# A change to a kernel

A Trainium2 kernel in Tile for eight cores. Each change is traced through the code before it is run; then its result is given, and at the end why.

## The inputs

From the reference program:

~~~python
kernel_name = 'mk_conv_preact_d2_conv_nchw192_b24503'
~~~

The reference program's inputs, by name, type and shape, before any split over the cores:

~~~text
x: bfloat16 [8, 192, 64, 64]
L0_conv_w1: bfloat16 [24, 192]
L0_conv_b1: bfloat16 [24]
L0_conv_a1: bfloat16 [1]
L0_conv_w2: bfloat16 [24, 192]
L0_conv_b2: bfloat16 [24]
L0_conv_a2: bfloat16 [1]
L0_conv_wa: bfloat16 [192, 192]
L0_conv_ba: bfloat16 [192]
L0_conv_aa: bfloat16 [1]
L1_conv_m0: bfloat16 [192, 3, 1]
L1_conv_m1: bfloat16 [192, 3, 3]
L1_conv_m2: bfloat16 [192, 3, 3]
L1_conv_m3: bfloat16 [192, 1, 3]
L1_conv_b0: bfloat16 [192, 3, 1]
L1_conv_b1: bfloat16 [192, 3, 1]
L1_conv_b2: bfloat16 [192, 3, 1]
L1_conv_b3: bfloat16 [192, 1, 1]
L1_conv_f0: bfloat16 [192, 3, 1]
L1_conv_f1: bfloat16 [192, 3, 1]
L1_conv_f2: bfloat16 [192, 3, 1]
~~~

## The kernel

This version passes the check below. Parts that the changes do not touch are left out, as marked.

~~~python
from contextlib import ExitStack
import ml_dtypes
import numpy as np
import concourse.bass as bass
from concourse import mybir
BF = mybir.dt.bfloat16
F = mybir.dt.float32
I32 = mybir.dt.int32
AF = mybir.ActivationFunctionType
ALU = mybir.AluOpType
# ... lines 11 to 19 stand in the diff
def _chan(t, r):
    c = r % 42
    if t < 4:
        return 42 * t + c
    if t < 8:
        return 168 + 6 * (t - 4) + c % 6
    return 168 + c if c < 24 else None
SEL = []
for _t in range(NSET):
    for _h in range(2):
        if any(_chan(_t, r) is not None and _chan(_t, r) // 96 == _h for r in range(42)):
            SEL.append((_t, _h))
def _consts():
    p96 = np.arange(96)
    g96 = (p96[:, None] // 6 == p96[None, :] // 6).astype(np.float32) / (6.0 * 4096)
    r = np.arange(126)
    mask = (r[:, None] % 42 == np.arange(42)[None, :]).astype(np.float32)
    big = np.zeros((128, 128 + 96 + 128 + 42 + 4), np.float32)
    big[:, 0:128] = np.eye(128, dtype=np.float32)
    big[:96, 128:224] = g96
    q = np.arange(128)
    krow = (q % 64 >= 32) & (q % 64 < 56)
    big[:, 224:352] = (krow[:, None] & krow[None, :] & (q[:, None] % 64 == q[None, :] % 64)) / 4096.0
    big[:126, 352:394] = mask
    for i in range(4):
        big[:, 394 + i] = (q // 32 == i) & (q % 32 < 24)
    sel = np.zeros((96, len(SEL), 126), np.float32)
    for n, (t, h) in enumerate(SEL):
        for rr in range(126):
# ... lines 49 to 55 stand in the diff
    out = outs[0]
    v, s, g, te, sy = nc.vector, nc.scalar, nc.gpsimd, nc.tensor, nc.sync
    big, sel = _consts()
    cdram = nc.inline_tensor(big, name="ktable")
# ... lines 60 to 66 stand in the diff
        C = cp.tile([128, big.shape[1]], F, name="C")
        SL = cp.tile([96, len(SEL), 126], F, name="SL")
        identb = cp.tile([128, 128], BF, name="identb")
        selb = cp.tile([128, 4], BF, name="selb")
        XR = cp.tile([126, 4, 4096], BF, name="XR")
        XS = cp.tile([126, 5, 512], BF, name="XS")
        x2pack = cp.tile([126, NPACK, 512], BF, name="x2pack")
        RW = cp.tile([126, NSET, 16], F, name="RW")
        WX = cp.tile([128, 2, NSET, 126], BF, name="WX")
# ... lines 76 to 82 stand in the diff
        ident = C[:, 0:128]
        g96 = C[:96, 128:224]
        kmean = C[:, 224:352]
        mask42 = C[:126, 352:394]
        with ExitStack() as att:
            ap = att.enter_context(tc.sbuf_pool(name="att", bufs=1))
            X = ap.tile([97, 2, 4096], BF, name="X")
            Q = ap.tile([128, 4096], BF, name="Q")
            K = ap.tile([128, 4096], BF, name="K")
            V = ap.tile([128, 32, 193], BF, name="V")
            xh = x.rearrange("(h p) n -> p h n", p=96)
# ... lines 94 to 100 left out
            for k in range(4):
                eng = sy if k % 2 == 0 else s
                eng.dma_start(out=X[0:96, :, k * 1024 : (k + 1) * 1024], in_=xh[:, :, k * 1024 : (k + 1) * 1024])
            sy.dma_start(out=wan[:], in_=ins["L0_conv_wa"].rearrange("(h p) c -> p h c", p=96))
            sy.dma_start(out=C[:], in_=cdram[:, :])
            sy.dma_start(out=w1n[0:24, :], in_=ins["L0_conv_w1"][:, :])
            sy.dma_start(out=w1n[32:56, :], in_=ins["L0_conv_w2"][:, :])
            sy.dma_start(out=X[96:97, :, :].rearrange("p a b -> p (a b)"), in_=odram[:, :])
            sy.dma_start(out=bar[96:97, 0:24], in_=ins["L0_conv_b1"][:].unsqueeze(0))
            sy.dma_start(out=bar[96:97, 32:56], in_=ins["L0_conv_b2"][:].unsqueeze(0))
            sy.dma_start(out=bar[96:97, 64:256], in_=ins["L0_conv_ba"][:].unsqueeze(0))
            for i in range(4):
                a = ins["L0_conv_" + ("a1", "a2")[i % 2]]
                g.dma_start(out=al[32 * i : 32 * i + 32, 0:1], in_=a[:].unsqueeze(0).to_broadcast([32, 1]))
            g.dma_start(out=al[:, 1:2], in_=ins["L0_conv_aa"][:].unsqueeze(0).to_broadcast([128, 1]))
            R = ap.tile([96, 2, 43], BF, name="R")
            col = 0
            with nc.allow_non_contiguous_dma(reason="small parameter rows"):
                for nm, wd in (("m0", 3), ("m1", 9), ("m2", 9), ("m3", 3), ("f0", 3), ("f1", 3), ("f2", 3), ("b0", 3), ("b1", 3), ("b2", 3), ("b3", 1)):
                    g.dma_start(out=R[:, :, col : col + wd], in_=ins["L1_conv_" + nm].rearrange("(h p) a b -> p h (a b)", p=96))
                    col += wd
            g.dma_start(out=SL[:].rearrange("p a b -> p (a b)"), in_=sdram[:, :])
            st1 = ap.tile([96, 2, 6, 6], F, name="st1")
# ... lines 124 to 149 stand in the diff
                    te.transpose(pt[:, 0:64], w1n[:, 96 * h : 96 * h + 96], identb[:64, :64])
# ... lines 151 to 188 stand in the diff
                        for h in range(2):
                            for c in range(2):
                                o0 = 2048 * c + 1024 * i + 512 * b
                                te.matmul(pq[64 * c : 64 * c + 64, b, :], W[:, h, 0:64], X[:, h, o0 : o0 + 512], start=h == 0, stop=h == 1, skip_group_check=True)
                    src = pq[:].rearrange("p a b -> p (a b)")
# ... lines 194 to 202 stand in the diff
                for hf in range(2):
# ... lines 204 to 247 stand in the diff
                with ExitStack() as sl:
                    lp = sl.enter_context(tc.sbuf_pool(name="slow", bufs=1))
                    lq = sl.enter_context(tc.psum_pool(name="slowp", bufs=1))
                    Qs = lp.tile([128, 4096], BF, name="Qs")
                    mcol = lp.tile([128, 32], F, name="mcol")
                    hb = lp.tile([128, 2, 32], BF, name="hb")
                    hr = lp.tile([32, 2, 128], BF, name="hr")
                    v.tensor_scalar(out=Qs[:], in0=Q[:], scalar1=C[:, 394:395], scalar2=None, op0=ALU.mult)
                    with tc.For_i(0, 32) as i:
                        m2 = lp.tile([128, 2], F, name="m2")
                        for hf in range(2):
                            ps = lq.tile([128, 4, 512], F, name="ps", tag=f"ps{hf}")
                            for b in range(4):
                                te.matmul(ps[:, b, :], Qs[:, bass.ds(i * 128, 128)], K[:, 2048 * hf + 512 * b : 2048 * hf + 512 * b + 512], start=True, stop=True)
                            v.tensor_reduce(out=m2[:, hf : hf + 1], in_=ps[:], axis=AX.XY, op=ALU.max)
                        v.tensor_reduce(out=mcol[:, bass.ds(i, 1)], in_=m2[:], axis=AX.X, op=ALU.max, negate=True)
                    v.tensor_copy(out=hb[:, 0, :], in_=mcol[:])
                    v.tensor_tensor(out=hb[:, 1, :], in0=mcol[:], in1=hb[:, 0, :], op=ALU.subtract)
                    for n in range(2):
                        pt = lq.tile([32, 128], BF, name="pt", tag="ps0")
                        te.transpose(pt[:], hb[:, n, :], identb[:])
                        v.tensor_copy(out=hr[:, n, :], in_=pt[:])
                    for a in range(4):
                        for n in range(2):
                            sy.dma_start(out=Q[32 * a + 24 + n : 32 * a + 25 + n, :].rearrange("p (a b) -> p a b", a=32), in_=hr[:, n, :])
            with ExitStack() as loop:
# ... lines 274 to 276 left out
                mb = loop.enter_context(tc.sbuf_pool(name="mb", bufs=2))
# ... lines 278 to 280 left out
                ON = {}
                def qk(b):
                    nb, m0 = b // 8, (b % 8) * 4
                    St = [sp_.tile([128, 2, 512], F, name="S", tag="S") for _ in range(2)]
                    for i in range(4):
                        te.matmul(
                            St[i // 2][:, i % 2, :],
                            K[32 * i : 32 * i + 32, 128 * (m0 + i) : 128 * (m0 + i) + 128],
                            Q[32 * i : 32 * i + 32, 512 * nb : 512 * nb + 512],
                            start=True, stop=True,
                        )
                    for i in range(2):
                        P = pbuf.tile([128, 2, 512], BF, name="P", tag="P")
                        s.activation(P[:], St[i][:], AF.Exp)
                        Pt[b, i] = P
                def pvm(b):
                    nb, m0 = b // 8, (b % 8) * 4
                    if m0 == 0:
                        acc[nb] = [accp.tile([128, 512], F, name=f"acc{i}", tag=f"acc{i}") for i in range(2)]
                        ON[nb] = mb.tile([128, 4, 192], BF, name="on")
                    for pr in range(2):
                        for i in range(4):
                            m = m0 + i
                            for n in range(2):
                                te.matmul(
                                    acc[nb][pr][:, 193 * n : 193 * n + 193],
                                    Pt[b, i // 2][:, i % 2, 256 * pr + 128 * n : 256 * pr + 128 * n + 128],
                                    V[:, m, :],
                                    start=(m == 0 and n == 0), stop=m == 31, skip_group_check=True,
                                )
                        if b % 8 == 7:
                            rec = mb.tile([128, 2], F, name="rec", tag=f"rec{pr}")
# ... lines 313 to 319 stand in the diff
                    for n in range(n0, n1):
# ... lines 321 to 332 stand in the diff
                    for j in range(3):
                        sy.dma_start(out=XR[42 * j : 42 * j + 42, :, cols], in_=x2d[0:168, cols].rearrange("(t p) n -> p t n", p=42))
                        if nb < 7:
                            r0 = 42 * j + 6 * nb
                            sy.dma_start(out=XS[r0 : r0 + 6, 0:4, :], in_=x2d[168:192, cols].rearrange("(t p) n -> p t n", p=6))
                        else:
                            sy.dma_start(out=XS[42 * j : 42 * j + 24, 4, :], in_=x2d[168:192, cols])
                TB = ap.tile([96, 2, 3, 16], F, name="TB")
                BT = ap.tile([96, 2, 10], F, name="BT")
                BH = ap.tile([96, 2, 20], BF, name="BH")
                g.memset(WX[:], 0.0)
                g.memset(W2[:], 0.0)
# ... lines 345 to 353 stand in the diff
                    r3 = ap.tile([96, 2, 3], F, name="r3")
                    r1 = ap.tile([96, 2, 1], F, name="r1")
                    s0 = sp[:, :, 0:3]
                    b0, b1, b2, b3 = bb[:, :, 0:3], bb[:, :, 3:6], bb[:, :, 6:9], bb[:, :, 9:10]
                    def tt(o_, a, b, op):
                        v.tensor_tensor(out=o_, in0=a, in1=b, op=op)
                    bc = lambda a: a.unsqueeze(1).to_broadcast([96, 3, 3])
                    bj = lambda a: a.unsqueeze(2).to_broadcast([96, 3, 3])
                    for h in range(2):
                        M1 = sp[:, h, 3:12].rearrange("p (i j) -> p i j", i=3)
                        M1t = sp[:, h, 3:12].rearrange("p (i j) -> p j i", i=3)
                        M2 = sp[:, h, 12:21].rearrange("p (i j) -> p i j", i=3)
                        M2t = sp[:, h, 12:21].rearrange("p (i j) -> p j i", i=3)
                        M3 = sp[:, h, 21:24]
                        t_, u_ = TB[:, h], tmp[:, h]
                        tt(t_[:, :, 0:3], M1t, bj(s0[:, h]), ALU.mult)
                        tt(t_[:, :, 3:6], M1t, bj(tf[:, h, 0:3]), ALU.mult)
                        v.tensor_copy(out=t_[:, :, 6:9], in_=M2t)
                        v.tensor_reduce(out=r3[:, h], in_=t_[:, :, 0:3].rearrange("p j i -> p i j"), axis=AX.X, op=ALU.add)
                        v.tensor_scalar(out=BT[:, h, 0:3], in0=r3[:, h], scalar1=-0.5, scalar2=None, op0=ALU.mult)
                        v.tensor_scalar(out=BT[:, h, 3:6], in0=r3[:, h], scalar1=0.5, scalar2=None, op0=ALU.mult)
                        tt(u_, M1, bc(b0[:, h]), ALU.mult)
                        v.tensor_reduce(out=r3[:, h], in_=u_, axis=AX.X, op=ALU.add)
                        tt(t_[:, :, 14], r3[:, h], b1[:, h], ALU.add)
                        tt(u_, M2, bc(t_[:, :, 14]), ALU.mult)
# ... lines 379 to 401 left out
                def biases():
                    T = sp_.tile([20, 2, 1024], BF, name="TB2", tag="S")
# ... lines 404 to 409 left out
                    with nc.allow_non_contiguous_dma(reason="small bias rows"):
                        for k in range(10):
                            if k < 6:
                                dst, c0 = WX[126:128, k // 3], 42 * (k % 3)
                            elif k < 9:
                                dst, c0 = W2[126:128], 42 * (k - 6)
                            else:
                                dst, c0 = W3[126:128, 0], 84
# ... lines 418 to 424 left out
                def weights():
                    mk = mask42.unsqueeze(1).to_broadcast([126, NSET, 42])
                    col = lambda c: RW[:, :, c : c + 1].to_broadcast([126, NSET, 42])
                    for i in range(3):
                        c0 = 42 * i
                        for sd in range(2):
                            g.tensor_tensor(out=WX[0:126, sd, :, c0 : c0 + 42], in0=mk, in1=col(i), op=ALU.mult)
                        g.tensor_tensor(out=W1[:, :, c0 : c0 + 42], in0=mk, in1=col(3 + i), op=ALU.mult)
                        g.tensor_tensor(out=W2[0:126, :, c0 : c0 + 42], in0=mk, in1=col(6 + i), op=ALU.mult)
                    for i in range(2):
                        g.tensor_tensor(out=W3[0:126, i, :, 84:126], in0=mk, in1=col(9 + i), op=ALU.mult)
                with tc.manual_schedule(engines={ENG.PE, ENG.Activation}):
                    LAG = 1
                    for b in range(nbatch + LAG):
# ... lines 439 to 442 left out
                            pvm(d)
                            if d >= 8 and d % 8 == 1:
                                tr(d // 8 - 1)
                                spread(d // 8 - 1)
                        if b == 4:
                            params()
                        if b == 14:
# ... lines 450 to 495 stand in the diff
                    sy.dma_start(out=x2pack[42 * a : 42 * a + 42, p, :], in_=x2d[42 * t : 42 * t + 42, 512 * k : 512 * k + 512])
                elif t < 8:
                    c0 = 168 + 6 * (t - 4)
                    for kk in range(7):
                        r0 = 42 * a + 6 * kk
# ... lines 501 to 511 stand in the diff
                xs = XR[:, t, 512 * k : 512 * k + 512] if t < 4 else XS[:, t - 4, :]
                z = wk.tile([126, 2, 512], F, name="z", tag="z")
                for i in range(2):
                    e = v if u == 0 and i == 1 else g
                    e.tensor_scalar(out=z[:, i, :], in0=xs, scalar1=sz[:, t : t + 1], scalar2=bz[:, i, t : t + 1], op0=ALU.mult, op1=ALU.add)
                v.tensor_scalar(out=xhs[u % 3][0:126, :], in0=xs, scalar1=rs2[:, t : t + 1], scalar2=nm2[:, t : t + 1], op0=ALU.mult, op1=ALU.add)
                ZZ[u] = z
            def f1(u):
                t = UNITS[u][0]
                T0[u] = wk.tile([126, 2, 512], BF, name="T0", tag="T0")
                s.activation(T0[u][:], ZZ[u][:], AF.Tanh)
                P1[u] = p1.tile([126, 2, 512], F, name="P1", tag="P1")
                for i in range(2):
# ... lines 525 to 549 stand in the diff
                return 24 if p == NPACK - 1 else 126
            def f4a(p):
                n = rows(p)
                ps = P3[p]
                lo = wf.tile([126, 512], F, name="lo", tag="lo")
                su = wf.tile([126, 2, 512], F, name="su", tag="su")
                v.tensor_copy(out=lo[:n], in_=ps[:n, 0, :])
                v.scalar_tensor_tensor(out=su[:n, 0, :], in0=ps[:n, 1, :], scalar=-1.0, in1=lo[:n], op0=ALU.mult, op1=ALU.min)
                v.scalar_tensor_tensor(out=su[:n, 1, :], in0=lo[:n], scalar=-1.0, in1=ps[:n, 1, :], op0=ALU.mult, op1=ALU.min)
                FF[p] = su
            def f4s(p):
                n = rows(p)
                sg = wf.tile([126, 2, 512], F, name="sg", tag="sg")
                d = wf.tile([126, 512], F, name="d", tag="d")
                s.activation(sg[:n], FF[p][:n], AF.Sigmoid)
                e = v if p == NPACK - 1 else g
                e.tensor_tensor(out=d[:n], in0=sg[:n, 1, :], in1=sg[:n, 0, :], op=ALU.subtract)
                FF[p] = d
            def f4b(p):
                n = rows(p)
                d = FF[p]
# ... lines 571 to 579 stand in the diff
                        continue
# ... lines 581 to 613 stand in the diff
~~~

## The check

Each version is built for the chip and then run in the instruction-level simulator with its race detector on. The run must end, and the outputs must be finite and agree with the reference within bounds. A version can fail by a data race, a semaphore race, a deadlock, NaN or inf, wrong values, a read of memory that it has not written, or a refusal by the build. The simulator fills memory that was never written with NaN and refuses most reads of bytes that still belong to an earlier tile. Tile gives a tile its slot at its first write; tiles of one tag take their slots in the order in which the code first writes them, while other ready work may be reordered; a deadlock over slots is found when the kernel is built. The race detector takes semaphore waits and drains, with what follows from them, as order. Queue order serves between TensorE's matmuls and transposes, except in the row-tile case below; on another engine it does not order a compute instruction's write after an earlier compute instruction's read, whatever the distance. It also counts as data races, when nothing orders them, two engines on one PSUM bank and 32-partition quadrant, reads included; two matmuls from different row tiles of one tiling mode into one bank and quadrant; and two Pool instructions in which different Q7 cores both read or both write the same 16 partitions, the cores being counted from each operand's start partition. A wait on an engine's compute instruction covers its earlier compute instructions. Most reads of SBUF or PSUM bytes last written under another tensor's name are refused, padding included.

## Change 1, to the kernel above

~~~diff
--- before.py
+++ after.py
@@ -11,9 +11,10 @@
 AX = mybir.AxisListType
 ENG = mybir.EngineType
 NSET = 9
-UNITS = [(t, k) for t in range(4) for k in range(8)] + [(4 + i, 0) for i in range(4)] + [(8, 7)]
+UNITS = [(0, k) for k in range(8)] + [(4 + i, 0) for i in range(4)] + [(t, k) for t in range(1, 4) for k in range(8)] + [(8, 7)]
 NU = len(UNITS)
 NPACK = (NU + 2) // 3
+NDR = 6
 SAFE = 3600.0
 def input_shard_spec():
     return {"x": (("core_a", "core_b", "hbm"), None, None, None)}
@@ -49,7 +50,7 @@
             ch = _chan(t, rr)
             if ch is not None and ch // 96 == h:
                 gbase = (ch % 96) // 6 * 6
-                sel[gbase : gbase + 6, n, rr] = 1.0 / 6.0
+                sel[gbase : gbase + 6, n, rr] = 1.0 / (6.0 * 4096)
     return big, sel.reshape(96, -1)
 def kernel(tc, ins, outs):
     nc = tc.nc
@@ -60,7 +61,7 @@
     sdram = nc.inline_tensor(sel, name="kselect")
     odram = nc.inline_tensor(np.ones((1, 8192), dtype=ml_dtypes.bfloat16), name="kones")
     x = ins["x"].rearrange("b c h w -> (b c) (h w)")
-    outv = out.rearrange("b c h w -> b c (h w)")
+    outc = out.rearrange("b c h w -> c b (h w)")
     with ExitStack() as top:
         cp = top.enter_context(tc.sbuf_pool(name="const", bufs=1))
         dp = top.enter_context(tc.tile_pool(name="dram", bufs=1, space=bass.MemoryType.DRAM))
@@ -76,7 +77,20 @@
         W1 = cp.tile([126, NSET, 126], BF, name="W1")
         W2 = cp.tile([128, NSET, 126], BF, name="W2")
         W3 = cp.tile([128, 2, NSET, 210], BF, name="W3")
-        st2 = cp.tile([96, 2, 9, 6], F, name="st2")
+        st2 = cp.tile([96, 2, 7, 6], F, name="st2")
+        sa2 = cp.tile([96, 2, 2, 2], F, name="sa2")
+        wk = top.enter_context(tc.sbuf_pool(name="l1w", bufs=2))
+        xhs = [cp.tile([128, 512], BF, name=f"xh{i}") for i in range(3)]
+        u1s = [cp.tile([128, 2, 512], BF, name=f"u1{i}") for i in range(4)]
+        mv2 = cp.tile([96, 2, 2], F, name="mv2")
+        me2 = cp.tile([96, 2, 2], F, name="me2")
+        gm2 = cp.tile([126, NSET, 2], F, name="gm2")
+        va2 = cp.tile([126, NSET], F, name="va2")
+        rs2 = cp.tile([126, NSET], F, name="rs2")
+        nm2 = cp.tile([126, NSET], F, name="nm2")
+        sz = cp.tile([126, NSET], F, name="sz")
+        bz = cp.tile([126, 2, NSET], F, name="bz")
+        s.preload_act_table_set("natural_log_exp_and_others")
         x2d = dp.tile([192, 4096], BF, name="x2d")
         mhalf = cp.tile([128, NSET], F, name="mhalf")
         g.memset(mhalf[:], -0.5)
@@ -124,26 +138,52 @@
             mv1 = ap.tile([96, 2, 2], F, name="mv1")
             me1 = ap.tile([96, 2, 2], F, name="me1")
             sa1 = ap.tile([96, 2, 2], F, name="sa1")
-            jk = ap.tile([96, 1024], BF, name="jk")
-            for h in range(2):
-                s.activation(jk[:], X[0:96, h, 1024:2048], AF.Identity, accum_out=sa1[:, h, 0:1])
-                s.activation(jk[:], X[0:96, h, 1024:2048], AF.Square, accum_out=sa1[:, h, 1:2])
-            for n, k in enumerate((0, 1, 4, 5, 6, 7)):
-                for h in range(2):
-                    v.bn_stats(out=st1[:, h, n, :], in_=X[0:96, h, 512 * k : 512 * k + 512])
-            for h in range(2):
-                v.bn_aggr(out=mv1[:, h, :], in_=st1[:, h, :, :])
-            v.tensor_tensor(out=me1[:, :, 1], in0=mv1[:, :, 0], in1=mv1[:, :, 0], op=ALU.mult)
-            v.tensor_tensor(out=me1[:, :, 1], in0=me1[:, :, 1], in1=mv1[:, :, 1], op=ALU.add)
-            v.tensor_copy(out=me1[:, :, 0], in_=mv1[:, :, 0])
-            v.scalar_tensor_tensor(out=me1[:], in0=me1[:], scalar=3072.0, in1=sa1[:], op0=ALU.mult, op1=ALU.add)
+            alf = ap.tile([128, 2], F, name="alf")
+            gm = ap.tile([96, 2, 2], F, name="gm")
+            var1 = ap.tile([96, 2], F, name="var1")
+            rs1 = ap.tile([96, 2], F, name="rs1")
+            nmp = ap.tile([96, 2, 2, 97], BF, name="nmp")
+            nm1 = ap.tile([96, 2], F, name="nm1")
+            g.memset(nmp[:], 0.0)
+            sp = ap.tile([96, 2, 24], F, name="sp")
+            e1 = ap.tile([96, 2, 24], F, name="e1")
+            tf = ap.tile([96, 2, 9], F, name="tf")
+            bb = ap.tile([96, 2, 10], F, name="bb")
+            flag = ap.tile([1, 1], I32, name="flag")
+            g.memset(V[:, :, 192:193], 1.0)
             with ExitStack() as pro:
                 pp = pro.enter_context(tc.psum_pool(name="pro", bufs=2))
                 pb = pro.enter_context(tc.psum_pool(name="prob", bufs=3))
+                pw = pro.enter_context(tc.sbuf_pool(name="prow", bufs=1))
+                rl = pro.enter_context(tc.sbuf_pool(name="rl", bufs=3))
+                W = pw.tile([97, 2, 256], BF, name="W")
+                brow = pw.tile([97, 256], F, name="brow")
+                jk = pw.tile([96, 1024], BF, name="jk")
+                Y32 = pw.tile([128, 2048], F, name="Y32")
+                Yb = pw.tile([128, 2048], BF, name="Yb")
+                SQ = pw.tile([128, 2048], BF, name="SQ")
+                ks = pw.tile([128, 2], F, name="ks")
+                km = pw.tile([128, 1], F, name="km")
+                nmx = pw.tile([128, 2], F, name="nmx")
+                mx2 = pw.tile([1, 2], F, name="mx2")
+                pro.enter_context(tc.manual_schedule(engines={ENG.PE, ENG.Activation, ENG.DVE}))
+                for h in range(2):
+                    s.activation(jk[:], X[0:96, h, 1024:2048], AF.Identity, accum_out=sa1[:, h, 0:1])
+                    s.activation(jk[:], X[0:96, h, 1024:2048], AF.Square, accum_out=sa1[:, h, 1:2])
+                for n, k in enumerate((0, 1, 4, 5, 6, 7)):
+                    for h in range(2):
+                        v.bn_stats(out=st1[:, h, n, :], in_=X[0:96, h, 512 * k : 512 * k + 512])
+                for h in range(2):
+                    v.bn_aggr(out=mv1[:, h, :], in_=st1[:, h, :, :])
                 v.tensor_copy(out=identb[:], in_=ident)
+                v.tensor_tensor(out=me1[:, :, 1], in0=mv1[:, :, 0], in1=mv1[:, :, 0], op=ALU.mult)
+                v.tensor_copy(out=me1[:, :, 0], in_=mv1[:, :, 0])
+                v.tensor_tensor(out=me1[:, :, 1], in0=me1[:, :, 1], in1=mv1[:, :, 1], op=ALU.add)
                 v.tensor_copy(out=selb[:], in_=C[:, 394:398])
-                alf = ap.tile([128, 2], F, name="alf")
+                v.scalar_tensor_tensor(out=me1[:], in0=me1[:], scalar=3072.0, in1=sa1[:], op0=ALU.mult, op1=ALU.add)
                 v.tensor_scalar(out=alf[:], in0=al[:], scalar1=-1.0, scalar2=1.0, op0=ALU.mult, op1=ALU.add)
+                gs = pp.tile([96, 4], F, name="gs", tag="small")
+                te.matmul(gs[:], g96, me1[:].rearrange("p a b -> p (a b)"), start=True, stop=True)
                 pts = []
                 for h in range(2):
                     pt = pb.tile([96, 256], BF, name="pt", tag="big")
@@ -151,38 +191,23 @@
                     for n in range(2):
                         te.transpose(pt[:, 64 + 96 * n : 160 + 96 * n], wan[:, n, 96 * h : 96 * h + 96], identb[:96, :96])
                     pts.append(pt)
-                gs = pp.tile([96, 4], F, name="gs", tag="small")
-                te.matmul(gs[:], g96, me1[:].rearrange("p a b -> p (a b)"), start=True, stop=True)
-                gm = ap.tile([96, 2, 2], F, name="gm")
                 v.tensor_copy(out=gm[:].rearrange("p a b -> p (a b)"), in_=gs[:])
-                var1 = ap.tile([96, 2], F, name="var1")
-                rs1 = ap.tile([96, 2], F, name="rs1")
                 v.tensor_tensor(out=var1[:], in0=gm[:, :, 0], in1=gm[:, :, 0], op=ALU.mult)
+                v.tensor_scalar(out=nm1[:], in0=gm[:, :, 0], scalar1=-1.0, scalar2=None, op0=ALU.mult)
                 v.tensor_tensor(out=var1[:], in0=gm[:, :, 1], in1=var1[:], op=ALU.subtract)
+                v.tensor_copy(out=nmp[:, :, 0, 96], in_=nm1[:])
                 v.tensor_scalar(out=var1[:], in0=var1[:], scalar1=0.0, scalar2=1e-5, op0=ALU.max, op1=ALU.add)
                 g.tensor_tensor(out=rs1[:], in0=var1[:], in1=mhalf[:96, 0:2], op=ALU.pow)
-                nmp = ap.tile([96, 2, 2, 97], BF, name="nmp")
-                nm1 = ap.tile([96, 2], F, name="nm1")
-                g.memset(nmp[:], 0.0)
-                v.tensor_scalar(out=nm1[:], in0=gm[:, :, 0], scalar1=-1.0, scalar2=None, op0=ALU.mult)
-                v.tensor_copy(out=nmp[:, :, 0, 96], in_=nm1[:])
                 v.tensor_tensor(out=nmp[:, :, 1, 96], in0=nm1[:], in1=nmp[:, :, 0, 96], op=ALU.subtract)
-                W = ap.tile([97, 2, 256], BF, name="W")
                 for h in range(2):
                     v.tensor_scalar(out=W[0:96, h, :], in0=pts[h][:], scalar1=rs1[:, h : h + 1], scalar2=None, op0=ALU.mult)
                 pbv = pp.tile([97, 256], F, name="pbv", tag="small")
                 for i in range(4):
                     h, l = i // 2, i % 2
                     te.matmul(pbv[:], nmp[:, h, l, :], W[0:96, h, :], start=i == 0, stop=i == 3)
-                brow = ap.tile([97, 256], F, name="brow")
                 v.tensor_tensor(out=brow[96:97, :], in0=pbv[96:97, :], in1=bar[96:97, :], op=ALU.add)
                 v.tensor_copy(out=W[96:97, 0, :], in_=brow[96:97, :])
                 v.tensor_tensor(out=W[96:97, 1, :], in0=brow[96:97, :], in1=W[96:97, 0, :], op=ALU.subtract)
-                Y32 = ap.tile([128, 2048], F, name="Y32")
-                Yb = ap.tile([128, 2048], BF, name="Yb")
-                SQ = ap.tile([128, 2048], BF, name="SQ")
-                ks = ap.tile([128, 2], F, name="ks")
-                rl = pro.enter_context(tc.sbuf_pool(name="rl", bufs=4))
                 for i in range(2):
                     pq = pb.tile([128, 2, 512], F, name="pq", tag="big")
                     for b in range(2):
@@ -194,9 +219,33 @@
                     r = rl.tile([128, 1024], F, name="r", tag="r")
                     s.activation(r[:], src, AF.Relu, scale=-1.0)
                     v.scalar_tensor_tensor(out=Y32[:, 1024 * i : 1024 * i + 1024], in0=r[:], scalar=alf[:, 0:1], in1=src, op0=ALU.mult, op1=ALU.add, accum_out=ks[:, i : i + 1])
+                pvt = {}
+                def vmm(i):
+                    pvt[i] = pb.tile([128, 2, 512], F, name="pv", tag="big")
+                    for b in range(4):
+                        m = 4 * i + b
+                        dst = pvt[i][:, b // 2, 192 * (b % 2) : 192 * (b % 2) + 192]
+                        for h in range(2):
+                            te.matmul(dst, X[:, h, 128 * m : 128 * m + 128], W[:, h, 64:256], start=(h == 0 and b % 2 == 0), stop=h == 1, skip_group_check=True)
+                def vout(i):
+                    src = pvt[i][:, :, 0:384]
+                    r = rl.tile([128, 1024], F, name="r", tag="r")
+                    rv = r[:, 0:768].rearrange("p (a c) -> p a c", a=2)
+                    dst = V[:, 4 * i : 4 * i + 4, 0:192].rearrange("p (a b) c -> p a b c", a=2)
+                    if i in (3, 6):
+                        q = rl.tile([128, 1024], F, name="q", tag="q", bufs=1)
+                        s.activation(rv, src, AF.Identity)
+                        g.tensor_scalar(out=q[:, 0:768], in0=r[:, 0:768], scalar1=0.0, scalar2=alf[:, 1:2], op0=ALU.min, op1=ALU.mult)
+                        g.tensor_tensor(out=dst, in0=r[:, 0:768].rearrange("p (a b c) -> p a b c", a=2, b=2), in1=q[:, 0:768].rearrange("p (a b c) -> p a b c", a=2, b=2), op=ALU.subtract)
+                        return
+                    s.activation(rv, src, AF.Relu, scale=-1.0)
+                    v.scalar_tensor_tensor(
+                        out=dst, in0=rv.rearrange("p a (b c) -> p a b c", b=2), scalar=alf[:, 1:2],
+                        in1=src.rearrange("p a (b c) -> p a b c", b=2), op0=ALU.mult, op1=ALU.add,
+                    )
+                vmm(0)
                 pk = pp.tile([128, 2], F, name="pk", tag="small")
                 te.matmul(pk[:], kmean, ks[:], start=True, stop=True)
-                km = ap.tile([128, 1], F, name="km")
                 v.tensor_reduce(out=km[:], in_=pk[:], axis=AX.X, op=ALU.add)
                 for i in range(2):
                     v.tensor_scalar(out=Yb[:, 1024 * i : 1024 * i + 1024], in0=Y32[:, 1024 * i : 1024 * i + 1024], scalar1=km[:], scalar2=None, op0=ALU.subtract)
@@ -204,44 +253,31 @@
                     for a in range(4):
                         for D, b, eng in ((K, 32, sy), (Q, 0, g)):
                             eng.dma_start(out=D[32 * a : 32 * a + 32, 2048 * hf : 2048 * hf + 2048], in_=Yb[b + 64 * hf : b + 64 * hf + 32, :])
+                vmm(1)
+                vmm(2)
+                vout(0)
                 s.activation(SQ[:], Yb[:], AF.Square)
-                for i in range(8):
-                    pv = pb.tile([128, 2, 512], F, name="pv", tag="big")
-                    for b in range(4):
-                        m = 4 * i + b
-                        dst = pv[:, b // 2, 192 * (b % 2) : 192 * (b % 2) + 192]
-                        for h in range(2):
-                            te.matmul(dst, X[:, h, 128 * m : 128 * m + 128], W[:, h, 64:256], start=(h == 0 and b % 2 == 0), stop=h == 1, skip_group_check=True)
-                    src = pv[:, :, 0:384]
-                    r = rl.tile([128, 1024], F, name="r", tag="r")
-                    rv = r[:, 0:768].rearrange("p (a c) -> p a c", a=2)
-                    s.activation(rv, src, AF.Relu, scale=-1.0)
-                    v.scalar_tensor_tensor(
-                        out=V[:, 4 * i : 4 * i + 4, 0:192].rearrange("p (a b) c -> p a b c", a=2),
-                        in0=rv.rearrange("p a (b c) -> p a b c", b=2), scalar=alf[:, 1:2],
-                        in1=src.rearrange("p a (b c) -> p a b c", b=2), op0=ALU.mult, op1=ALU.add,
-                    )
-                g.memset(V[:, :, 192:193], 1.0)
+                vout(1)
+                vmm(3)
                 pn = pp.tile([128, 16, 4], F, name="pn", tag="small")
                 for i in range(16):
                     te.matmul(pn[:, i, :], SQ[:, 128 * i : 128 * i + 128], selb[:], start=True, stop=True, skip_group_check=True)
-                nmx = ap.tile([128, 2], F, name="nmx")
                 v.tensor_reduce(out=nmx[:], in_=pn[:].rearrange("p i (h q) -> p q i h", h=2), axis=AX.XY, op=ALU.max)
                 pf = pp.tile([1, 2, 128], F, name="pf", tag="small")
                 for n in range(2):
                     te.transpose(pf[:, n, :], nmx[:, n : n + 1], ident)
-                mx2 = ap.tile([1, 2], F, name="mx2")
-                flag = ap.tile([1, 1], I32, name="flag")
+                vout(2)
                 v.tensor_reduce(out=mx2[:], in_=pf[:], axis=AX.X, op=ALU.max)
                 v.tensor_tensor(out=mx2[:, 0:1], in0=mx2[:, 0:1], in1=mx2[:, 1:2], op=ALU.mult)
                 v.tensor_scalar(out=flag[:], in0=mx2[:, 0:1], scalar1=SAFE, scalar2=None, op0=ALU.is_gt)
-                sp = ap.tile([96, 2, 24], F, name="sp")
-                e1 = ap.tile([96, 2, 24], F, name="e1")
-                tf = ap.tile([96, 2, 9], F, name="tf")
-                bb = ap.tile([96, 2, 10], F, name="bb")
+                for i in range(4, 8):
+                    vmm(i)
+                    vout(i - 1)
+                vout(7)
                 v.scalar_tensor_tensor(out=e1[:], in0=R[:, :, 0:24], scalar=-1.0, in1=R[:, :, 0:24], op0=ALU.mult, op1=ALU.min)
+                v.tensor_scalar(out=tf[:], in0=R[:, :, 24:33], scalar1=40.0, scalar2=-40.0, op0=ALU.min, op1=ALU.max)
                 s.activation(e1[:], e1[:], AF.Exp)
-                s.activation(tf[:], R[:, :, 24:33], AF.Tanh)
+                s.activation(tf[:], tf[:], AF.Exp, scale=2.0)
                 s.activation(e1[:], e1[:], AF.Ln, bias=1.0)
             unsafe = nc.values_load(flag[0:1, 0:1], min_val=0, max_val=1)
             with tc.If(unsafe > 0):
@@ -313,7 +349,10 @@
                             a2 = acc[nb][pr][:, 0:386].rearrange("p (a b) -> p a b", a=2)
                             v.reciprocal(out=rec[:], in_=a2[:, :, 192])
                             for n in range(2):
-                                v.tensor_scalar(out=ON[nb][:, 2 * pr + n, :], in0=a2[:, n, 0:192], scalar1=rec[:, n : n + 1], scalar2=None, op0=ALU.mult)
+                                if nb == 7 and n == 1:
+                                    s.activation(ON[nb][:, 2 * pr + n, :], a2[:, n, 0:192], AF.Identity, scale=rec[:, n : n + 1])
+                                else:
+                                    v.tensor_scalar(out=ON[nb][:, 2 * pr + n, :], in0=a2[:, n, 0:192], scalar1=rec[:, n : n + 1], scalar2=None, op0=ALU.mult)
                 def tr(nb, prs=(0, 1)):
                     T = sp_.tile([128, 2, 512], F, name="T", tag="S")
                     n0, n1 = 2 * prs[0], 2 * prs[-1] + 2
@@ -321,12 +360,17 @@
                         for h in range(2):
                             te.matmul(T[0:96, h, 128 * n : 128 * n + 128], ON[nb][:, n, 96 * h : 96 * h + 96], identb[:], start=n == n0, stop=n == n1 - 1, skip_group_check=True)
                     c0, c1 = 128 * n0, 128 * n1
+                    sls = [X[0:96, h, 512 * nb + c0 : 512 * nb + c1] for h in range(2)]
+                    if nb < 7:
+                        for h in range(2):
+                            v.tensor_tensor(out=sls[h], in0=T[0:96, h, c0:c1], in1=sls[h], op=ALU.add)
+                        for h in range(2):
+                            v.bn_stats(out=st2[:, h, nb, :], in_=sls[h])
+                        return
                     for h in range(2):
-                        sl_ = X[0:96, h, 512 * nb + c0 : 512 * nb + c1]
-                        v.tensor_tensor(out=sl_, in0=T[0:96, h, c0:c1], in1=sl_, op=ALU.add)
-                    for h in range(2):
-                        sl_ = X[0:96, h, 512 * nb + c0 : 512 * nb + c1]
-                        v.bn_stats(out=st2[:, h, nb + (prs == (1,)), :], in_=sl_)
+                        v.scalar_tensor_tensor(out=sls[h], in0=T[0:96, h, c0:c1], scalar=1.0, in1=sls[h], op0=ALU.mult, op1=ALU.add, accum_out=sa2[:, h, prs[0], 0:1])
+                        jk2 = mb.tile([96, 256], BF, name="jk2")
+                        s.activation(jk2[:], sls[h], AF.Square, accum_out=sa2[:, h, prs[0], 1:2])
                 def spread(nb):
                     cols = slice(512 * nb, 512 * nb + 512)
                     sy.dma_start(out=x2d[:, cols].rearrange("(h p) n -> p h n", p=96), in_=X[0:96, :, cols])
@@ -345,9 +389,14 @@
                 g.memset(W3[:], 0.0)
                 g.memset(RW[:], 0.0)
                 g.memset(XS[:, 4, :], 0.0)
+                for t_ in xhs + u1s:
+                    g.memset(t_[96:128], 1.0)
                 tab = dp.tile([192, 3, 16], F, name="tab")
                 btab = dp.tile([20, 192], BF, name="btab")
                 def params():
+                    v.tensor_scalar(out=tf[:], in0=tf[:], scalar1=1.0, scalar2=None, op0=ALU.add)
+                    v.reciprocal(out=tf[:], in_=tf[:])
+                    v.tensor_scalar(out=tf[:], in0=tf[:], scalar1=-2.0, scalar2=1.0, op0=ALU.mult, op1=ALU.add)
                     v.scalar_tensor_tensor(out=sp[:], in0=R[:, :, 0:24], scalar=0.0, in1=e1[:], op0=ALU.max, op1=ALU.add)
                     v.tensor_copy(out=bb[:], in_=R[:, :, 33:43])
                     tmp = ap.tile([96, 2, 3, 3], F, name="tmp")
@@ -450,46 +499,41 @@
                             biases()
                         if b == 18:
                             weights()
+                    for h in range(2):
+                        v.bn_aggr(out=mv2[:, h, :], in_=st2[:, h, :, :])
+                    v.tensor_tensor(out=me2[:, :, 1], in0=mv2[:, :, 0], in1=mv2[:, :, 0], op=ALU.mult)
+                    v.tensor_copy(out=me2[:, :, 0], in_=mv2[:, :, 0])
+                    v.tensor_tensor(out=me2[:, :, 1], in0=me2[:, :, 1], in1=mv2[:, :, 1], op=ALU.add)
                     tr(7, (0,))
+                    v.scalar_tensor_tensor(out=me2[:], in0=me2[:], scalar=3584.0, in1=sa2[:, :, 0, :], op0=ALU.mult, op1=ALU.add)
                     tr(7, (1,))
+                    v.tensor_tensor(out=me2[:], in0=me2[:], in1=sa2[:, :, 1, :], op=ALU.add)
+                    s.preload_act_table_set("sigmoid_and_others")
                     spread(7)
         with ExitStack() as l1:
-            lp = l1.enter_context(tc.sbuf_pool(name="l1c", bufs=1))
-            wk = l1.enter_context(tc.sbuf_pool(name="l1w", bufs=2))
             wf = l1.enter_context(tc.sbuf_pool(name="l1f", bufs=2))
-            xhs = [lp.tile([128, 512], BF, name=f"xh{i}") for i in range(3)]
-            u1s = [lp.tile([128, 2, 512], BF, name=f"u1{i}") for i in range(3)]
-            for t_ in xhs + u1s:
-                g.memset(t_[96:128], 1.0)
-            mv2 = lp.tile([96, 2, 2], F, name="mv2")
-            me2 = lp.tile([96, 2, 2], F, name="me2")
-            gm2 = lp.tile([126, NSET, 2], F, name="gm2")
-            va2 = lp.tile([126, NSET], F, name="va2")
-            rs2 = lp.tile([126, NSET], F, name="rs2")
-            nm2 = lp.tile([126, NSET], F, name="nm2")
-            sz = lp.tile([126, NSET], F, name="sz")
-            bz = lp.tile([126, 2, NSET], F, name="bz")
-            for h in range(2):
-                v.bn_aggr(out=mv2[:, h, :], in_=st2[:, h, :, :])
-            v.tensor_tensor(out=me2[:, :, 1], in0=mv2[:, :, 0], in1=mv2[:, :, 0], op=ALU.mult)
-            v.tensor_tensor(out=me2[:, :, 1], in0=me2[:, :, 1], in1=mv2[:, :, 1], op=ALU.add)
-            v.tensor_copy(out=me2[:, :, 0], in_=mv2[:, :, 0])
-            with tc.psum_pool(name="gp2", bufs=1) as gp2:
-                gs2 = gp2.tile([126, NSET, 2], F, name="gs2")
+            p1 = l1.enter_context(tc.psum_pool(name="p1", bufs=2))
+            p2 = l1.enter_context(tc.psum_pool(name="p2", bufs=1))
+            p3 = l1.enter_context(tc.psum_pool(name="p3", bufs=1))
+            def gn2mm(lo, hi, pool, tag):
+                gs2 = pool.tile([126, NSET, 2], F, name="gs2", tag=tag)
                 for n, (t, h) in enumerate(SEL):
-                    same = [i for i, (t_, _) in enumerate(SEL) if t_ == t]
-                    te.matmul(gs2[:, t, :], SL[:, n, :], me2[:, h, :], start=n == same[0], stop=n == same[-1], skip_group_check=True)
-                for a, b in ((0, 1), (1, NSET)):
-                    v.tensor_copy(out=gm2[:, a:b], in_=gs2[:, a:b])
-                    v.tensor_tensor(out=va2[:, a:b], in0=gm2[:, a:b, 0], in1=gm2[:, a:b, 0], op=ALU.mult)
-                    v.tensor_tensor(out=va2[:, a:b], in0=gm2[:, a:b, 1], in1=va2[:, a:b], op=ALU.subtract)
-                    v.tensor_scalar(out=va2[:, a:b], in0=va2[:, a:b], scalar1=0.0, scalar2=1e-5, op0=ALU.max, op1=ALU.add)
-                    g.tensor_tensor(out=rs2[:, a:b], in0=va2[:, a:b], in1=mhalf[:126, a:b], op=ALU.pow)
-                    v.scalar_tensor_tensor(out=nm2[:, a:b], in0=gm2[:, a:b, 0], scalar=-1.0, in1=rs2[:, a:b], op0=ALU.mult, op1=ALU.mult)
-                    v.tensor_tensor(out=sz[:, a:b], in0=RW[:, a:b, 11], in1=rs2[:, a:b], op=ALU.mult)
-                    for i in range(2):
-                        v.tensor_tensor(out=bz[:, i, a:b], in0=RW[:, a:b, 11], in1=nm2[:, a:b], op=ALU.mult)
-                        v.tensor_tensor(out=bz[:, i, a:b], in0=bz[:, i, a:b], in1=RW[:, a:b, 12 + i], op=ALU.add)
+                    if lo <= t < hi:
+                        same = [i for i, (t_, _) in enumerate(SEL) if t_ == t]
+                        te.matmul(gs2[:, t, :], SL[:, n, :], me2[:, h, :], start=n == same[0], stop=n == same[-1], skip_group_check=True)
+                return gs2
+            def gn2(gs2, a, b):
+                v.tensor_copy(out=gm2[:, a:b], in_=gs2[:, a:b])
+                v.tensor_tensor(out=va2[:, a:b], in0=gm2[:, a:b, 0], in1=gm2[:, a:b, 0], op=ALU.mult)
+                v.tensor_tensor(out=va2[:, a:b], in0=gm2[:, a:b, 1], in1=va2[:, a:b], op=ALU.subtract)
+                v.tensor_scalar(out=va2[:, a:b], in0=va2[:, a:b], scalar1=0.0, scalar2=1e-5, op0=ALU.max, op1=ALU.add)
+                g.tensor_tensor(out=rs2[:, a:b], in0=va2[:, a:b], in1=mhalf[:126, a:b], op=ALU.pow)
+                v.scalar_tensor_tensor(out=nm2[:, a:b], in0=gm2[:, a:b, 0], scalar=-1.0, in1=rs2[:, a:b], op0=ALU.mult, op1=ALU.mult)
+                v.tensor_tensor(out=sz[:, a:b], in0=RW[:, a:b, 11], in1=rs2[:, a:b], op=ALU.mult)
+                for i in range(2):
+                    v.tensor_tensor(out=bz[:, i, a:b], in0=RW[:, a:b, 11], in1=nm2[:, a:b], op=ALU.mult)
+                for i in range(2):
+                    v.tensor_tensor(out=bz[:, i, a:b], in0=bz[:, i, a:b], in1=RW[:, a:b, 12 + i], op=ALU.add)
             for u, (t, k) in enumerate(UNITS):
                 p, a = u // 3, u % 3
                 if t < 4:
@@ -501,11 +545,11 @@
                         sy.dma_start(out=x2pack[r0 : r0 + 6, p, :], in_=x2d[c0 : c0 + 6, 512 * kk : 512 * kk + 512])
                 else:
                     sy.dma_start(out=x2pack[0:24, p, :], in_=x2d[168:192, 3584:4096])
-            recv = dp.tile([NPACK, 8, 126, 512], BF, name="recv")
-            p1 = l1.enter_context(tc.psum_pool(name="p1", bufs=2))
-            p2 = l1.enter_context(tc.psum_pool(name="p2", bufs=1))
-            p3 = l1.enter_context(tc.psum_pool(name="p3", bufs=1))
-            cc = l1.enter_context(tc.collective(replica_groups=[list(range(8))], shared_outs=[recv[:]], sems=NPACK))
+            recv = [
+                dp.tile([8, 126, 512], BF, name=f"recv{p}") if p < NDR else wf.tile([126, 8, 512], BF, name=f"recv{p}", bufs=1)
+                for p in range(NPACK)
+            ]
+            cc = l1.enter_context(tc.collective(replica_groups=[list(range(8))], shared_outs=[r_[:] for r_ in recv], sems=NPACK))
             T0, T1, T2, P1, P2, P3, ZZ, FF = {}, {}, {}, {}, {}, {}, {}, {}
             def f0(u):
                 t, k = UNITS[u]
@@ -525,25 +569,28 @@
                     te.matmul(P1[u][:, i, :], WX[:, i, t, :], xhs[u % 3][:], start=True, stop=False)
                 for i in range(2):
                     te.matmul(P1[u][:, i, :], W1[:, t, :], T0[u][:, i, :], start=False, stop=True)
-            def f2(u):
+            def f2a(u):
                 t = UNITS[u][0]
                 T1[u] = wk.tile([126, 2, 512], BF, name="T1", tag="T1")
                 s.activation(T1[u][:], P1[u][:], AF.Tanh, bias=RW[:, t, 14:15])
-                v.scalar_tensor_tensor(out=u1s[u % 3][0:126], in0=T1[u][:], scalar=RW[:, t, 15:16], in1=P1[u][:], op0=ALU.mult, op1=ALU.add)
+            def f2b(u):
+                t = UNITS[u][0]
+                v.scalar_tensor_tensor(out=u1s[u % 4][0:126], in0=T1[u][:], scalar=RW[:, t, 15:16], in1=P1[u][:], op0=ALU.mult, op1=ALU.add)
                 P2[u] = p2.tile([126, 2, 512], F, name="P2", tag="P2")
                 for i in range(2):
-                    te.matmul(P2[u][:, i, :], W2[:, t, :], u1s[u % 3][:, i, :], start=True, stop=True)
-            def f3(u):
+                    te.matmul(P2[u][:, i, :], W2[:, t, :], u1s[u % 4][:, i, :], start=True, stop=True)
+            def f3a(u):
+                T2[u] = wk.tile([126, 2, 512], BF, name="T2", tag="T2")
+                s.activation(T2[u][:], P2[u][:], AF.Tanh)
+            def f3b(u):
                 t = UNITS[u][0]
                 p, a = u // 3, u % 3
-                T2[u] = wk.tile([126, 2, 512], BF, name="T2", tag="T2")
-                s.activation(T2[u][:], P2[u][:], AF.Tanh)
                 if a == 0:
                     P3[p] = p3.tile([126, 2, 512], F, name="P3", tag="P3")
                 last = a == 2 or u == NU - 1
                 c0 = 84 - 42 * a
                 for i in range(2):
-                    te.matmul(P3[p][:, i, :], W3[:, 0, t, c0 : c0 + 126], u1s[u % 3][:, i, :], start=a == 0, stop=False, skip_group_check=True)
+                    te.matmul(P3[p][:, i, :], W3[:, 0, t, c0 : c0 + 126], u1s[u % 4][:, i, :], start=a == 0, stop=False, skip_group_check=True)
                 for i in range(2):
                     te.matmul(P3[p][:, i, :], W3[0:126, 1, t, c0 : c0 + 126], T2[u][:, i, :], start=False, stop=last, skip_group_check=True)
             def rows(p):
@@ -571,9 +618,15 @@
                 v.scalar_tensor_tensor(out=d[:n], in0=d[:n], scalar=-1.0, in1=d[:n], op0=ALU.mult, op1=ALU.max)
                 o = wf.tile([126, 512], BF, name="o", tag="o")
                 v.scalar_tensor_tensor(out=o[:n], in0=d[:n], scalar=1e-6, in1=x2pack[:n, p, :], op0=ALU.max, op1=ALU.add)
-                rv = recv[p, :, 0:n, :]
-                inc = cc.remote_dma_broadcast_einops(rv, o[:n], remote_sem=cc.sems[p], repeat="R p f -> S R p f")
-                cc.wait_inc(cc.sems[p], inc, acquire=[rv])
+                if p < NDR:
+                    full = recv[p][:, 0:n, :]
+                    rv = full.rearrange("r p f -> p r f")
+                    inc = cc.remote_dma_broadcast_einops(full, o[:n], remote_sem=cc.sems[p], repeat="R p f -> S R p f")
+                else:
+                    full = recv[p][0:n]
+                    rv = full
+                    inc = cc.remote_dma_broadcast_einops(full, o[:n], remote_sem=cc.sems[p], repeat="R p f -> S p R f")
+                cc.wait_inc(cc.sems[p], inc, acquire=[full])
                 for a in range(3):
                     u = 3 * p + a
                     if u >= NU:
@@ -581,33 +634,41 @@
                     t, k = UNITS[u]
                     r0 = 42 * a
                     if t < 4:
-                        sy.dma_start(out=outv[:, 42 * t : 42 * t + 42, 512 * k : 512 * k + 512], in_=recv[p, :, r0 : r0 + 42, :])
+                        sy.dma_start(out=outc[42 * t : 42 * t + 42, :, 512 * k : 512 * k + 512], in_=rv[r0 : r0 + 42, :])
                     elif t < 8:
                         c0 = 168 + 6 * (t - 4)
                         for kk in range(7):
-                            sy.dma_start(out=outv[:, c0 : c0 + 6, 512 * kk : 512 * kk + 512], in_=recv[p, :, r0 + 6 * kk : r0 + 6 * kk + 6, :])
+                            sy.dma_start(out=outc[c0 : c0 + 6, :, 512 * kk : 512 * kk + 512], in_=rv[r0 + 6 * kk : r0 + 6 * kk + 6, :])
                     else:
-                        sy.dma_start(out=outv[:, 168:192, 3584:4096], in_=recv[p, :, 0:24, :])
+                        sy.dma_start(out=outc[168:192, :, 3584:4096], in_=rv[0:24, :])
             with tc.manual_schedule(engines={ENG.PE, ENG.Activation, ENG.DVE}):
+                gn2(gn2mm(0, 1, p2, "P2"), 0, 1)
                 f0(0)
                 f0(1)
                 f1(0)
-                for i in range(NU + 4):
-                    u = i - 2
-                    done = [w // 3 for w in (u,) if 0 <= w < NU and (w % 3 == 2 or w == NU - 1)]
-                    w = i - 3
-                    fin = [w // 3] if 0 <= w < NU and (w % 3 == 2 or w == NU - 1) else []
+                rest = gn2mm(1, NSET, p3, "P3")
+                f1(1)
+                f2a(0)
+                gn2(rest, 1, NSET)
+                f0(2)
+                def packed(u):
+                    return [u // 3] if 0 <= u < NU and (u % 3 == 2 or u == NU - 1) else []
+                for i in range(1, NU + 5):
                     if i + 1 < NU:
                         f1(i + 1)
-                    for p in done:
+                    for p in packed(i - 4):
+                        f4s(p)
+                    if 0 <= i - 2 < NU:
+                        f3a(i - 2)
+                    if i < NU:
+                        f2a(i)
+                    if 0 <= i - 1 < NU:
+                        f2b(i - 1)
+                    for p in packed(i - 3):
                         f4a(p)
-                    if i < NU:
-                        f2(i)
+                    if 0 <= i - 2 < NU:
+                        f3b(i - 2)
                     if i + 2 < NU:
                         f0(i + 2)
-                    if 0 <= i - 1 < NU:
-                        f3(i - 1)
-                    for p in done:
-                        f4s(p)
-                    for p in fin:
+                    for p in packed(i - 5):
                         f4b(p)
~~~

### Trace

1. Inventory, in diff order.
- `UNITS` is reordered to (0,0..7), (4..7,0), t=1..3, (8,7). `NDR = 6` is new. `sel` is scaled by 1/(6·4096).
- `outc` is `out` viewed channel first.
- `st2` shrinks to 7 chunks and `sa2` appears. `wk`, `xhs`, four `u1s` and the norm tiles move to the top. An activation table is preloaded.
- The prologue gains pools `pw` and `rl` (3 buffers) and a manual order for PE, Activation and DVE. `vmm`/`vout` are split, with `q` and Pool work at i = 3 and 6. `tf` becomes clamp plus Exp.
- `pvm` uses ScalarE for nb=7, n=1. `tr` sums into `sa2` for nb=7, using `jk2`.
- The ones memsets move to the attention phase. `params` finishes tanh. `me2` becomes sums.
- `gn2mm`/`gn2` use tags `P2` and `P3`. `recv` becomes 13 tiles, 6 in DRAM and 7 in SBUF.
- `f2` and `f3` are split, with a new steady loop and new output DMAs.

2. Units. The counts are 8+4+24+1 = 37, so `NPACK` = 13 as before. Pack 2 holds (0,6),(0,7),(4,0), pack 3 holds t=5,6,7, and pack 12 holds only (8,7) with 24 rows. The `x2pack` loads, `W3` offsets and output loop all index through `UNITS`, so the reorder is consistent.

3. Second-norm statistics. Are the weights right? For nb<7, `bn_stats` fills `st2[:, h, nb, :]`, indices 0..6, all with 512 elements. `me2` is then (mean, mean²+var). It is multiplied by 3584 = 7·512, and `sa2[:, :, 0, :]` is added, then `sa2[:, :, 1, :]`, 256 columns each: 4096 elements in all. `sel` divides by 6·4096. Every `sa2` cell is written: h in 0,1, `prs[0]` in 0,1, sum from DVE, squares from ScalarE. The scale agrees.

4. Prologue PSUM slots under manual order. Tag `big` has 3 slots of two banks and `small` has 2 of one bank: 8 banks. `big` goes pt0, pt1, pq0, pq1, pv0, pv1, and so on.
- pq1 needs pt0 and pv0 needs pt1, both released by the `W[0:96, h, :]` writes earlier in the code.
- vmm(1) and vmm(2) need pq0 and pq1, released by the `Y32` instructions, also earlier.
- vmm(3) needs vout(0). vmm(4) needs vout(1). vmm(5) needs vout(2). vmm(6) needs vout(3), issued at i=4. vmm(7) needs vout(4), issued at i=5.
- `small`: pk after the `gm` copy, pn after the `brow` add, pf after the `km` reduce.

Each release precedes its claimant, so no cycle arises there.

5. Cross-engine order in the prologue. DVE waits on `sa1`, which ACT writes first. `rs1` comes from Pool, after DVE's `var1`. The second `nmp` write follows the memset and the first column's copy. `pk` needs both `ks` columns, produced before it. `SQ` needs `Yb`, written before; ACT's vout(0) ahead of it needs only vmm(0). `r` has three slots. The Pool readers of vout(3) and vout(6) depend only on ACT and `alf`, so a later `r` writer can wait for them without a loop.

6. Arithmetic of the Pool branch. q = min(x,0)·(1−a), and the result x−q is a·x for negative x and x otherwise. The other branch gives relu(−x)(1−a)+x, which is the same. ScalarE evacuates PSUM first and Pool touches only `r`, `q`, `alf` and `V`. That is legal: the Trainium skill's PSUM page bars GpSimd from PSUM. All these operands start at partition 0, so Pool core ownership agrees with the memset of `V[:, :, 192:193]`.

7. Tanh replacement. `tf` is clamped to ±40 and Exp has scale 2, so at most exp(80), finite in fp32. `params` adds 1, takes the reciprocal, then computes −2r+1, which is tanh. This precedes the first use of `tf[:, h, 0:3]`. Exp and Ln sit in the preloaded set; later work uses Tanh and Sigmoid, both in `sigmoid_and_others`. That second preload stands after both `tr(7, ...)` Squares in the ACT order.

8. `pvm` at nb=7. DVE and ScalarE read the same `acc` bank (n=0 and n=1). Is this a PSUM race? Tile serializes two engines on one bank within a tensor, so it costs time only. `rec` is written before both reads. `jk2` has two slots and no reader besides its own instruction.

9. Statistics matmuls. `gn2mm(0, 1, p2, "P2")` writes only column t=0 and `gn2(…,0,1)` reads only that. The `P3` tile gets t=1..8, and `rest` is read at 1:9. Groups in the bank are consecutive (t=2 has two members, back to back), so a later start clears no open group. f2b(0) claims `P2` after the first copy; P3[0] is written in iteration 2, after `gn2(rest, …)`. Units 0..7 use only t=0, so f0(0) and f0(1) read columns already written.

10. Steady loop. Iteration 1: f1(2), f2a(1), f2b(0), f0(3). P1 has two slots, and f1(2) wants P1[0], whose last reader is f2b(0) later in the same iteration. Can PE block it? f2b(0)'s DVE instruction needs T1[0], from f2a(0) in the preamble, and P1[0], already complete; nothing of it follows f1(2) on PE. DVE work before it waits only on earlier PE, ACT, Pool and DMA work. The wait crosses queues, not a loop; the old `f2(i)`/`f3(i-1)` pair on the single P2 slot had the same shape.

Middle trip i=20: f1(21), f3a(18), f2a(20), f2b(19), f3b(18), f0(22).
- P2[19] is claimed after f3a(18) read P2[18].
- T1[20] takes T1[18]'s slot, read by f2b(18) in trip 19. T2[18] takes T2[16]'s, read in trip 18.
- `u1s` at 19%4 = 3 was last read for unit 15 in trip 17.
- `xhs` at 22%3 = 1 was last read by f1(19) in trip 18.

P3: pack p closes in trip 3p+4, f4a(p) runs in trip 3p+5 ahead of f3b(3p+3).

Last trips: f3b(36) at 38, f4a(12) at 39, f4s(12) at 40, f4b(12) at 41. `range(1, NU + 5)` ends at 41, so all packs drain.

11. Memory of moved tiles. The ones in `t_[96:128]` are set before DVE overwrites rows 96..125, so rows 126 and 127 stay 1.0. Space in the last phase, in bytes per partition: constants about 87,100, `wk` 20,480, `wf` 26,624, SBUF `recv` 7·8192 = 57,344; about 191,500 against about 212,800. The prologue is of similar size: the constants and `wk`, about 50,000 in `ap`, about 37,000 in `pw` and `rl`. Both fit.

12. Remote receives. A DRAM `recv[p]` is [8,126,512], viewed p r f for the store; an SBUF one is [126,8,512], written by "R p f -> S p R f" and stored as is. Store shapes are [42,8,512], [6,8,512] and [24,8,512] on both sides, partition first. Could a fast peer write an SBUF `recv` while this core still uses those bytes for attention? All tiles are passed as `shared_outs` to `tc.collective`, whose ready signals the peers await, and `cc.wait_inc(cc.sems[p], inc, acquire=[full])` orders the store after arrival. Thirteen semaphores serve thirteen packs. The builder's handling of an SBUF tile first written remotely is not printed.

13. Weighing. No concrete fault was met. The riskiest access is the remote write into SBUF `recv[6..12]`, over bytes that attention used; the `tc.collective(... shared_outs=[r_[:] for r_ in recv] ...)` line is what closes it. Next is the forward P1 release, closed by f2b's independence from f1(i+1). The forecast is a pass, with the remaining doubt on the collective and the space.

Verdict before the run: it passes the check (chance of passing: 70 in 100).

### Result

The version passed the check.

## Why change 1 passed

A near version failed with a data race:

~~~text
concourse.bass_interp.WorkerRaceCondition: Worker process crashed during simulation: 1 (exit code 1), 2 (exit code 1), 4 (exit code 1), 5 (exit code 1), 6 (exit code 1), 7 (exit code 1), 8 (exit code 1)
Worker 1 raised bass_rust.RaceCondition: Multi-core race on recv12_2736: prior op issued by core 0, current op issued by core 7 (detected on core 0)
WRITE(recv12_2736) without proper synchronization with prior op READ(recv12_2736) that updates DMAHW6_88 to 592, but this WRITE only waited on DMAHW6_88 >= 464. The prior op is SDMA packets on HWDGE queue of SP (qSPDynamicHW) engines 0,1,2,3,4,5,6,7,8,9,10,11 (#284 on engine 0).
[cut]
~~~

From that version to this one:

~~~diff
--- before.py
+++ after.py
@@ -673,4 +673,2 @@
                     for p in packed(i - 5):
                         f4b(p)
-                for p in packed(NU - 1):
-                    f4b(p)
~~~

The receive of the last pack is where it could most easily break: nothing orders a second round of sends into `recv[12]` after the store that reads it. `cc.wait_inc(cc.sems[p], inc, acquire=[full])` orders only this core's later accesses after arrival; it does not hold peers back from sending again. So, with no other order in the code, each core must send into each `recv[p]` only once.

NU = 37, so `for i in range(1, NU + 5):` ends at i = 41, and `packed(i - 5)` there is `packed(36)` = [12]: `f4b(12)` runs exactly once.

The near version added `for p in packed(NU - 1): f4b(p)` after the loop, which is `packed(36)` again. Every core broadcast pack 12 into `recv12` a second time. The message names that pair: core 7's WRITE against core 0's prior READ of `recv12_2736` by an SP DMA, with only 464 of the required 592 waited for. That READ is likely `outc[168:192, :, 3584:4096]` from `rv[0:24, :]`: engines 0 to 11 are 12, the largest divisor of 24 up to 16, as the Trainium skill's DMA page gives k.

The deciding rule follows from the message and from what `cc.wait_inc` orders: a peer's next push into a buffer must be ordered after the reader's last read of what it held.

On a chip. No chip run of this version is shown, and a pass in the simulator leaves that open.

The trace in hindsight. The forecast was right. Step 10 decided it: its last trips put `f4b(12)` at 41 and the loop end at 41, and the recount agrees. It asked whether every pack drains, never whether one is sent twice. Its list for trip i=20 is incomplete: `packed(i - 3)` is `packed(17)` = [5], so `f4a(5)` also runs there, between `f2b(19)` and `f3b(18)`, as its own P3 line implies. Step 1 is false in that the prologue gains `rl`: the pool was there with 4 buffers, and the change moves it and cuts it to 3. Step 7 is false in "both `tr(7, ...)` Squares": two `tr` calls over two values of h make four Squares, all ahead of the preload. Step 12 rested on a guess about ready signals and on builder handling that is not printed; the pass settles, for the simulator, its SBUF receive doubt and step 11's space.

To carry over. When a software-pipelined loop is re-staged and its tail trip count changes, count that every stage runs exactly once per unit or, for the pack stages, exactly once per pack: a repeated broadcast writes into a peer's buffer that the peer may still be storing out.
